# Generated state-space kernel, block-masked attention product, and routed LoRA feed-forward layer

A Trainium2 kernel in raw Bass, and a series of changes to it. Each change is traced through the code, then its result is given.

The 128 heads are cut into `TILES` = 16 tiles of `HT` = 8 heads by 16 channels, so each tile fills 128 partitions with rows of `L` = 1024. For each tile, tables of exponentials and sines are combined into `b_sb` and `v_sb`, multiplied on the PE into `turnp`, and turned into rows through `rows_out`; the attention product follows in `acc_a`, and the base and expert products in `acc_b`. The attention weights are masked and centred, these and the base weights are transposed, all weights are split into a high and a low part, and each of these products is the sum of three matmuls over these parts. The first two tiles are interleaved with this weight preparation, `steps` runs the following tiles, and the last tile is finished separately. Five engine programs run in one `nc.Block`, and hand-placed semaphores alone order them, including their turns on the eight PSUM banks of `acc_a`, `acc_b`, `turnp`, `small` and `xps`.

## The inputs

The reference program's inputs, by name, type and shape:

~~~text
x: float32 [16, 128, 64, 2]
L0_tok_log_dt: float32 [128, 2]
L0_tok_Lambda: float32 [64, 2]
L0_attn_weight: float32 [1024, 1024]
L0_attn_mask: int32 [1024, 1024]
L0_ffn_W_base: float32 [1024, 1024]
L0_ffn_b_base: float32 [1024]
L0_ffn_W_router: float32 [8, 1024]
L0_ffn_b_router: float32 [8]
L0_ffn_lora_A: float32 [8, 1024, 16]
L0_ffn_lora_B: float32 [8, 16, 1024]
~~~

## The kernel

This version passes the check below. Parts that the changes do not touch are left out, as marked.

~~~python
import concourse.bass as bass
from concourse import mybir
from contextlib import ExitStack
C, H, N, L = 16, 128, 64, 1024
E, R = 8, 16
P = 128
HT = P // C
TILES = H // HT
KC = L // P
HALF = 512
NA, NB1, NB0 = 8, 8, 16
NM = NA + NB0 + NB1
SA, SB0, SB1 = slice(0, NA), slice(NA, NA + NB0), slice(NA + NB0, NM)
CAT = E * R + E
NWT = L // P
LN_EPS, REC_EPS = 1e-5, 1e-7
K_ID, K_BLK, K_MUL, K_OFF, K_COL = 0, P, 2 * P, 2 * P + NM, 2 * P + 2 * NM
COL_G, COL_H, COL_S, COL_NS, COL_BX, COL_BY, COL_HALF, COL_BQ, COL_EPS = range(9)
K_ALL = K_COL + 9
ROUND = 12582912.0
TWO_PI = 6.28318500518798828125
INV_TWO_PI = 0.15915494309189535
LOG2E, LN2_HI, LN2_LO = 1.4426950408889634, 0.693359375, -2.12194440054690583e-4
DT_STEPS = 14
ROUNDS = (slice(0, 2 * HT), slice(2 * HT, H))
ARG_STEPS, Q_NORM, Q_STEPS = 2, 10, 12
# ... lines 27 to 43 left out
def build_vit_tower(nc, x, log_dt, lam, w_attn, mask, w_base, b_base, w_router, b_router, lora_a, lora_b,
                    consts, out):
    F, FR, I32, BF = mybir.dt.float32, mybir.dt.float32r, mybir.dt.int32, mybir.dt.bfloat16
    ALU, ACT, AX = mybir.AluOpType, mybir.ActivationFunctionType, mybir.AxisListType
    with ExitStack() as ctx:
        def sb(name, shape, dt=F):
            return ctx.enter_context(nc.sbuf_tensor(name, shape, dt))
        def sb_twice(raw_name, raw_shape, raw_dt, name, shape):
            with nc.sbuf_tensor(raw_name, raw_shape, raw_dt) as raw:
                pass
            return raw, sb(name, shape, FR)
        def ps(name, shape):
            return ctx.enter_context(nc.psum_tensor(name, shape, F))
        def sem(name):
            return ctx.enter_context(nc.semaphore(name))
        wa_raw, wa_lo = sb_twice("wa_raw", [P, NWT, L], F, "wa_lo", [P, NWT, KC, P])
        wb_raw, wb_lo = sb_twice("wb_raw", [P, NWT, L], F, "wb_lo", [P, NWT, KC, P])
        mask_raw, wb_hi = sb_twice("mask_raw", [P, NWT, L], I32, "wb_hi", [P, NWT, KC, P])
        wa_hi = sb("wa_hi", [P, NWT, KC, P], FR)
        wr_raw, wr = sb_twice("wr_raw", [P, KC, 2, CAT], F, "wr", [P, KC, 2, CAT])
        lb_raw, lb_lo = sb_twice("lb_raw", [P, L], F, "lb_lo", [P, L])
# ... lines 65 to 68 left out
        dt_k, dt_r, dt_p, dt_w = (sb(n, [P, 2]) for n in ("dt_k", "dt_r", "dt_p", "dt_w"))
        kst = sb("kst", [P, K_ALL])
        lam_sb = sb("lam_sb", [P, 2])
        dec, turn = sb("dec", [P, H]), sb("turn", [P, H])
# ... lines 73 to 99 left out
        cat = sb("cat", [P, CAT])
        wa_sum, wa_neg = sb("wa_sum", [P, NWT]), sb("wa_neg", [P, NWT])
        mask_sum = sb("mask_sum", [P, NWT, L // 32])
        acc_a = ps("acc_a", [P, L])
        acc_b = ps("acc_b", [P, L])
        turnp = ps("turnp", [P, L])
        small = ps("small", [P, HALF])
        xps = ps("xps", [P, HALF])
        consts_in, ldt_in, lam_in, bias_in, biasr_in, lora_in, lorb_in, rt_in, x_in = (sem(n) for n in (
            "consts_in", "ldt_in", "lam_in", "bias_in", "biasr_in", "lora_in", "lorb_in", "rt_in", "x_in"))
        wa_in = [sem(f"wa_in{j}") for j in range(NWT)]
        wb_in = [sem(f"wb_in{j}") for j in range(NWT)]
        mask_in = [sem(f"mask_in{j}") for j in range(NWT)]
        out_stored = [sem("out_stored0"), sem("out_stored1")]
        dt_step, dt_t, turn_step, arg_step, arg_a, arg_f = (sem(n) for n in (
# ... lines 115 to 117 left out
        mask_summed, blk_ready = sem("mask_summed"), sem("blk_ready")
        wa_masked, wa_mean, wa_centred, wa_t, wa_high, wa_copied, wa_low = (sem(n) for n in (
            "wa_masked", "wa_mean", "wa_centred", "wa_t", "wa_high", "wa_copied", "wa_low"))
        wa_low_direct, wa_mean_last, wa_centred_last = (sem(n) for n in (
            "wa_low_direct", "wa_mean_last", "wa_centred_last"))
        wb_t, wb_high, wb_low = (sem(n) for n in ("wb_t", "wb_high", "wb_low"))
        rt_t, rt_copied, cat_hi, cat_lo = (sem(n) for n in ("rt_t", "rt_copied", "cat_hi", "cat_lo"))
        lorb_hi, lorb_lo = sem("lorb_hi"), sem("lorb_lo")
        x_twice, w_ready, tab_chain, tab_exponent, tab_phase, tab_exp, tab_sin = (sem(n) for n in (
# ... lines 127 to 129 left out
        rows_out = nc.dram_tensor("rows_out", (4, 32, L), F, kind="Internal").ap()
        kt_ready, kt_hi, kt_lo, kt_turned, h1_in, h1_summed, h1_stat, h1_dev = (sem(n) for n in (
            "kt_ready", "kt_hi", "kt_lo", "kt_turned", "h1_in", "h1_summed", "h1_stat", "h1_dev"))
        attn_ready, rs1_chain, h2_ready, h2_mean, h2_centred, h2_square, h2_dev, rs2_chain = (sem(n) for n in (
            "attn_ready", "rs1_chain", "h2_ready", "h2_mean", "h2_centred", "h2_square", "h2_dev", "rs2_chain"))
# ... lines 135 to 138 left out
        mean_added = sem("mean_added")
        ident = kst[:, K_ID:K_ID + P]
        def col(i):
            return kst[:, K_COL + i:K_COL + i + 1]
        flat = lambda b: b[:, :, :, :].rearrange("p x y z -> p (x y z)")
        wa_rows = [wa_raw[:, j, :] for j in range(NWT)]
        wb_rows = [wb_raw[:, j, :] for j in range(NWT)]
        mask_rows = [mask_raw[:, j, :] for j in range(NWT)]
        rt_rows = E * KC
        rt_stage = hw_sb[0:rt_rows, :, :].rearrange("p e r -> p (e r)")
        cat_raw = wr_raw[:, :, 1, :]
        slot = [b[:, 2 * H * i:2 * H * (i + 1)].rearrange("p (s h) -> p s h", s=2)
                for b in (lb_raw, bias) for i in range(4)]
        def block_bank(j):
            bank = acc_a[:, HALF:L] if j % 2 else acc_a[:, 0:HALF] if j < NWT // 2 else small
            return bank[:, 0:L // 32]
        BY_POOL = (1, 3, 5)
        CENTRE_LAST = 4
        HK = KC // 2
        def raw_half(i):
            return wa_raw[:, i // 2, (i % 2) * HALF:(i % 2 + 1) * HALF]
        def half_bank(i):
            return acc_b[:, (i % 2) * HALF:(i % 2 + 1) * HALF]
        def raws(n):
            return sum(2 for j in BY_POOL if j < n // 2) + (n % 2 if n // 2 in BY_POOL else 0)
        def half_of(w, i):
            return w[:, i // 2, (i % 2) * HK:(i % 2 + 1) * HK, :].rearrange("p k n -> p (k n)")
        G, Q, HG = 4, 4, HT // 4
        kt_pairs = turnp[:, :].rearrange("p (g a x) -> p g a x", g=G, a=NA)
        v_second = turnp[:, :].rearrange("p (h a c) -> p h a c", h=HT, a=NA)
        def by_pair(v):
            return v[:, :, :].rearrange("p a (g x) -> p g a x", g=G)
        def turned_of(t):
            return tmp[:, :] if not later(t, 2) else flat(b_sb)
# ... lines 173 to 176 left out
        xy_1, pp_1, qq_1 = (two_h_n(spare[:, a:b], n) for a, b, n in (
            (HALF, HALF + 2 * HT * NA, NA), (HALF + 2 * HT * NA, HALF + 4 * HT * NA, NB1),
            (HALF + 4 * HT * NA, HALF + 4 * HT * NA + 2 * HT * NB0, NB0)))
        g_1, h_1 = (h_n(spare_lo[:, i * HT * (NA + NB0):(i + 1) * HT * (NA + NB0)], NA + NB0) for i in range(2))
        k_1 = h_n(spare_lo[:, 0:HT * NM], NM)
        a_1 = h_n(spare_lo[:, HALF:HALF + HT * NB1], NB1)
        x_v = x.rearrange("c (t h) n r -> t h c (n r)", h=HT)
        out_v = out.rearrange("c (t h) l -> t h c l", h=HT)
        lora_v = lora_a.rearrange("e (k p) r -> k p e r", p=P)
        LOOP = range(2, TILES - 4)
        def steps(eng, step):
            with eng.Fori(0, len(LOOP) // 2) as i:
                for u in range(2):
                    step(i * 2 + (LOOP.start + u), (LOOP.start + u) % 2)
            for t in range(LOOP.stop, TILES):
                step(t, t % 2)
        def whole(b):
            return b[:, :, :, :]
        def phases_of(t):
            return (u_1, k_1, g_1, h_1, a_1) if at(t, 1) else (u_t[:, :, :], k_t, g_t, h_t, a_t[:, :, :])
        def er_of(t):
            return er_1 if at(t, 1) else er_t[:, :, :]
        def sines_of(t):
            return (xy_1, pp_1, qq_1) if at(t, 1) else (whole(xy), whole(pp), whole(qq))
        def b_factors(t, i):
            _, p_, q_ = sines_of(t)
            return (p_[:, i].unsqueeze(3).to_broadcast([P, HT, NB1, NB0]),
                    q_[:, i].unsqueeze(2).to_broadcast([P, HT, NB1, NB0]))
        def b_terms(b):
            return b[:, :].rearrange("p (h x y) -> p h x y", h=HT, x=NB1)
        def real(t):
            return not isinstance(t, int) or 0 <= t < TILES
        def later(t, first):
            return not isinstance(t, int) or t >= first
        def at(t, n):
            return isinstance(t, int) and t == n
        def x2_of(t):
            return (x1_hi, x1_lo) if at(t, TILES - 1) else (x2_hi, x2_lo)
        def x1_of(t):
            return (x2_hi, x2_lo) if at(t, 0) else (x1_hi, x1_lo)
        block = ctx.enter_context(nc.Block())
        @block.sync
        def _(sp):
            def load_x(t):
                if later(t, 1):
                    sp.wait_ge(x_twice, t)
                sp.dma_start(xn[:, :, :].rearrange("p n r -> p (n r)"), x_v[t]).then_inc(x_in, 16)
            def k_rows(t):
                sp.wait_ge(kt_turned, t + 1)
                if at(t, 1):
                    sp.wait_ge(h2_ready, t)
                for q in range(Q):
                    sp.dma_start(rows_out[:, :, q * 256:(q + 1) * 256].rearrange("g r x -> r g x"),
                                 turned_of(t)[q * 32:(q + 1) * 32, :].rearrange("r (g x) -> r g x", g=G)).then_inc(k_out, 16)
                sp.wait_ge(k_out, (t + 1) * 16 * Q)
                sp.dma_start(h1[:, :], rows_out.rearrange("g r l -> (g r) l")).then_inc(h1_in, 16)
            sp.dma_start(ldt[:, :], log_dt).then_inc(ldt_in, 16)
            sp.dma_start(kst[:, :], consts).then_inc(consts_in, 16)
            for j in range(NWT):
                sp.dma_start(mask_rows[j], mask[j * P:(j + 1) * P, :]).then_inc(mask_in[j], 16)
                sp.dma_start(wa_rows[j], w_attn[j * P:(j + 1) * P, :]).then_inc(wa_in[j], 16)
            load_x(1)
            for j in range(NWT):
                sp.dma_start(wb_rows[j], w_base[j * P:(j + 1) * P, :]).then_inc(wb_in[j], 16)
            for k in range(KC):
                sp.dma_start(cat_raw[:, k, 0:E * R].rearrange("p (e r) -> p e r", e=E), lora_v[k]).then_inc(lora_in, 16)
            load_x(2)
            sp.dma_start(bias_r[:, :], b_router.partition_broadcast(P)).then_inc(biasr_in, 16)
            k_rows(0)
            k_rows(1)
            sp.wait_ge(q_ready, len(ROUNDS))
            sp.dma_start(lb_raw[:, :], lora_b.rearrange("e r l -> (e r) l")).then_inc(lorb_in, 16)
            sp.dma_start(bias[:, :], b_base.partition_broadcast(P)).then_inc(bias_in, 16)
            load_x(3)
            k_rows(2)
            load_x(4)
            def store(t, par, cols=slice(0, L)):
                sp.dma_start(out_v[t][:, :, cols], h2[par][:, cols]).then_inc(out_stored[par], 16)
            sp.wait_ge(out_ready, 1)
            store(0, 0)
            def step(t, par):
                if real(t + 3):
                    load_x(t + 3)
                if real(t + 1):
                    k_rows(t + 1)
                sp.wait_ge(out_ready, t)
                store(t - 1, 1 - par)
            steps(sp, step)
            for n in range(2):
                sp.wait_ge(out_ready, TILES + n)
                store(TILES - 1, 1, slice(n * HALF, (n + 1) * HALF))
            sp.wait_ge(out_stored[0], 8 * TILES)
            sp.wait_ge(out_stored[1], 8 * TILES + 16)
        @block.tensor
        def _(pe):
            def block_sums(j):
                pe.wait_ge(mask_summed, j + 1)
                if j >= 2:
                    pe.wait_ge(wa_masked, j - 1)
                pe.matmul(block_bank(j), kst[:, K_BLK:K_BLK + P], mask_sum[:, j, :],
                          start=True, stop=True).then_inc(blk_ready, 1)
            def dt_transposes():
                pe.wait_ge(consts_in, 16)
                pe.wait_ge(dt_step, DT_STEPS)
                for r in range(2):
                    mm = pe.transpose(small[:, r * P:(r + 1) * P], dt_p[:, r:r + 1].to_broadcast([P, P]), ident)
                mm.then_inc(dt_t, 1)
            def keep_clock(bank, n):
                for _ in range(n):
                    pe.matmul(bank[:, 2 * P:4 * P], ident, kst[:, 0:2 * P], start=True, stop=True)
            def wa_transposes(j):
                if j < CENTRE_LAST:
                    pe.wait_ge(wa_centred, j + 1)
                else:
                    pe.wait_ge(wa_centred_last, j + 1 - CENTRE_LAST)
                for i in (2 * j, 2 * j + 1):
                    if i >= 2:
                        pe.wait_ge(wa_high, i - 1)
                        if (i - 2) // 2 in BY_POOL:
                            pe.wait_ge(wa_copied, raws(i - 1))
                        else:
                            pe.wait_ge(wa_low_direct, i - 1 - raws(i - 1))
                    for k in range(HK):
                        every_eighth = wa_rows[j].rearrange("p (n k) -> p k n", k=KC)[:, i % 2 * HK + k, :]
                        mm = pe.transpose(half_bank(i)[:, k * P:(k + 1) * P], every_eighth, ident)
                    mm.then_inc(wa_t, 1)
            def wa_rows_ready(n):
                pe.wait_ge(wa_high, 2 * n)
                pe.wait_ge(wa_low, raws(2 * n) // 2)
                pe.wait_ge(wa_low_direct, 2 * n - raws(2 * n))
            def wb_half(i):
                j = i // 2
                if i >= 2:
                    pe.wait_ge(wb_high, i - 1)
                    pe.wait_ge(wb_low, i - 1)
                else:
                    pe.wait_ge(wa_high, 2 * NWT)
                    pe.wait_ge(wa_copied, raws(2 * NWT))
                    pe.wait_ge(wa_low_direct, 2 * NWT - raws(2 * NWT))
                pe.wait_ge(wb_in[j], 16)
                for k in range(HK):
                    c = (i % 2 * HK + k) * P
                    mm = pe.transpose(half_bank(i)[:, k * P:(k + 1) * P], wb_rows[j][:, c:c + P], ident)
                mm.then_inc(wb_t, 1)
            def x_transposes(t):
                pe.wait_ge(x_twice, t + 1)
                if later(t, 1):
                    pe.wait_ge(v_ready, t)
                for r in range(2):
                    mm = pe.transpose(xps[:, r * P:(r + 1) * P], xd[:, r, :, :].rearrange("p d n -> p (d n)"), ident)
                mm.then_inc(w_ready, 1)
            def k_transposed(t):
                pe.wait_ge(v_ready, t + 1)
                pe.wait_ge(b_ready, t + 1)
                if later(t, 1):
                    pe.wait_ge(kt_turned, t)
                for h in range(HT):
                    mm = pe.matmul(kt_pairs[:, h // HG, :, h % HG * C:(h % HG + 1) * C],
                                   b_sb[:, h, :, :].rearrange("p x y -> p (x y)"),
                                   v_sb[:, h, :, :], start=True, stop=True)
                mm.then_inc(kt_ready, 1)
            def h2_transposes(t, par):
                pe.wait_ge(h2_centred, t + 1)
                for k in range(KC):
                    mm = pe.transpose(turnp[:, k * P:(k + 1) * P], h2[par][:, k * P:(k + 1) * P], ident)
                mm.then_inc(h2t_ready, 1)
            def product_part(acc, n, a, w, k, first, last):
                cols = acc[:, n * HALF:(n + 1) * HALF].rearrange("p (j n) -> p j n", n=P)
                rows = w[:, n * HK:(n + 1) * HK, k, :] if k is not None else \
                    w[:, n * HALF:(n + 1) * HALF].rearrange("p (j n) -> p j n", n=P)
                return pe.matmul(cols, a, rows, start=first, stop=last)
            def product(acc, hi, lo, w_hi, w_lo, k, first, last, halves=(0, 1)):
                for a, w in ((hi, w_hi), (hi, w_lo), (lo, w_hi)):
                    for n in halves:
                        mm = product_part(acc, n, a, w, k, first and a is hi and w is w_hi, last and a is lo)
                return mm
            def first_attention(n, chunks, beside=None):
                for k in chunks:
                    mm = product(acc_a, x2_hi[:, k, :], x2_lo[:, k, :], wa_hi, wa_lo, k, k == 0, k == KC - 1, (n,))
                    if n == 1 and k == KC - 1:
                        mm.then_inc(attn_ready, 1)
                    if beside is not None and k in beside:
                        wb_half(beside[k])
            def lora_router(t):
                x_hi, x_lo = x2_of(t)
                for k in range(KC):
                    pe.matmul(small[:, 0:2 * CAT], x_hi[:, k, :], wr[:, k, :, :].rearrange("p s n -> p (s n)"),
                              start=k == 0, stop=False)
                    mm = pe.matmul(small[:, 0:CAT], x_lo[:, k, :], wr[:, k, 0, :], start=False, stop=k == KC - 1)
                mm.then_inc(cat_ready, 1)
            def gated_transpose(t):
                pe.wait_ge(hw_ready, t + 1)
                pe.transpose(small[:, 0:P], hw_sb[:, :, :].rearrange("p e r -> p (e r)"), ident).then_inc(hwt_ready, 1)
            def base(t, k, halves=(0, 1)):
                x_hi, x_lo = x2_of(t)
                product(acc_b, x_hi[:, k, :], x_lo[:, k, :], wb_hi, wb_lo, k, k == 0, False, halves)
            def experts(halves=(0, 1)):
                product(acc_b, hw_hi[:, :], hw_lo[:, :], lb_hi, lb_lo, None, False, True, halves).then_inc(ffn_ready, 1)
            def attention(t, k):
                mm = product(acc_a, x1_hi[:, k, :], x1_lo[:, k, :], wa_hi, wa_lo, k, k == 0, k == KC - 1)
                if k == KC - 1:
                    mm.then_inc(attn_ready, 1)
            def step(t, par):
                pe.wait_ge(kt_turned, t + 1)
                h2_transposes(t - 1, 1 - par)
                pe.wait_ge(kt_lo, t + 1)
                for k in range(KC):
                    attention(t, k)
                pe.wait_ge(h2t_lo, t)
                if real(t + 1):
                    k_transposed(t + 1)
                pe.wait_ge(hwt_lo, t - 1)
                lora_router(t - 1)
                pe.wait_ge(out_ready, t - 1)
                for k in range(KC):
                    if k == 2 and real(t + 2):
                        x_transposes(t + 2)
                    if k == KC // 2 and at(t, TILES - 1):
                        h2_transposes(t, par)
                    if k == KC - 3:
                        gated_transpose(t - 1)
                    base(t - 1, k)
                pe.wait_ge(hwt_lo, t)
                experts()
            dt_transposes()
            block_sums(0)
            block_sums(1)
            wa_transposes(0)
            x_transposes(0)
            block_sums(2)
            wa_transposes(1)
            block_sums(3)
            pe.wait_ge(wa_masked, 3)
            keep_clock(acc_a, 3)
            wa_transposes(2)
            block_sums(4)
            keep_clock(acc_a, 4)
            k_transposed(0)
            keep_clock(acc_a, 2)
            wa_transposes(3)
            block_sums(5)
            block_sums(6)
            block_sums(7)
            wa_transposes(4)
            x_transposes(1)
            keep_clock(acc_a, 6)
            wa_transposes(5)
            pe.wait_ge(kt_lo, 1)
            wa_rows_ready(NWT // 2)
            first_attention(0, range(0, 2))
            wa_transposes(6)
            first_attention(0, range(2, 4))
            wa_transposes(7)
            first_attention(0, range(4, 6))
            pe.wait_ge(rt_in, 16)
            pe.transpose(small[:, HALF - rt_rows:HALF], rt_stage, ident[0:rt_rows, 0:rt_rows]).then_inc(rt_t, 1)
            x_transposes(2)
            wb_half(0)
            wb_half(1)
            first_attention(0, range(6, KC))
            k_transposed(1)
            wa_rows_ready(NWT)
            first_attention(1, range(KC), {0: 2, 2: 3, 3: 4, 4: 5, 6: 6, 7: 7})
            pe.wait_ge(kt_turned, 2)
            keep_clock(turnp, 4)
            wb_half(8)
            keep_clock(turnp, 2)
            pe.wait_ge(h2_ready, 1)
            pe.wait_ge(kt_lo, 2)
            half = {1: 9, 2: 10, 3: 11, 4: 12, 5: 13, 6: 14}
            for k in range(KC):
                attention(1, k)
                if k == KC // 2 - 1:
                    pe.wait_ge(kt_turned, 2)
                    h2_transposes(0, 0)
                if k in half:
                    wb_half(half[k])
            wb_half(15)
            pe.wait_ge(h2t_lo, 1)
            pe.wait_ge(cat_lo, 1)
            lora_router(0)
            pe.wait_ge(wb_high, 2 * NWT)
            pe.wait_ge(wb_low, 2 * NWT)
            for k in range(KC):
                if k == KC // 2:
                    k_transposed(2)
                if k == KC - 3:
                    x_transposes(3)
                if k == KC - 2:
                    keep_clock(xps, 7)
                    gated_transpose(0)
                base(0, k)
            pe.wait_ge(lorb_lo, 1)
            pe.wait_ge(hwt_lo, 1)
            experts()
            steps(pe, step)
            pe.wait_ge(h2t_lo, TILES)
            pe.wait_ge(hwt_lo, TILES - 1)
            lora_router(TILES - 1)
            pe.wait_ge(out_ready, TILES - 1)
            for k in range(KC):
                base(TILES - 1, k, (0,))
            for k in range(KC // 2):
                base(TILES - 1, k, (1,))
            gated_transpose(TILES - 1)
            for k in range(KC // 2, KC):
                base(TILES - 1, k, (1,))
            pe.wait_ge(hwt_lo, TILES)
            experts((0,))
            experts((1,))
        @block.scalar
        def _(act):
            def q_tanh(r):
                hs = ROUNDS[r]
                act.wait_ge(arg_a, r + 1)
                act.activation(slot[5][:, :, hs], slot[1][:, :, hs], ACT.Tanh, scale=0.5).then_inc(tanh_done, 1)
            def q_sines(r):
                hs = ROUNDS[r]
                act.wait_ge(arg_f, r + 1)
                act.activation(slot[6][:, :, hs], slot[2][:, :, hs], ACT.Sin, scale=TWO_PI)
                act.activation(slot[7][:, :, hs], slot[2][:, :, hs], ACT.Sin, scale=TWO_PI / 2).then_inc(half_sines, 1)
            def wa_centre(j):
                act.wait_ge(wa_masked, j + 1)
                act.activation(wa_neg[:, j:j + 1], wa_sum[:, j:j + 1], ACT.Copy, scale=-1.0 / L).then_inc(wa_mean, 1)
                act.wait_ge(wa_mean, j + 1)
                act.activation(wa_rows[j], wa_rows[j], ACT.Identity, bias=wa_neg[:, j:j + 1]).then_inc(wa_centred, 1)
            def wa_copies(j):
                for i in (2 * j, 2 * j + 1):
                    act.wait_ge(wa_t, i + 1)
                    act.activation(half_of(wa_hi, i), half_bank(i), ACT.Copy).then_inc(wa_high, 1)
                if j in BY_POOL:
                    for i in (2 * j, 2 * j + 1):
                        act.activation(raw_half(i), half_bank(i), ACT.Copy).then_inc(wa_copied, 1)
            def wb_highs(i):
                act.wait_ge(wb_t, i + 1)
                if i == 0:
                    act.wait_ge(mask_summed, NWT)
                act.activation(half_of(wb_hi, i), half_bank(i), ACT.Copy).then_inc(wb_high, 1)
            def x_rows_twice(t):
                act.wait_ge(x_in, t * 16 + 16)
                if later(t, 1):
                    act.wait_ge(w_ready, t)
                for r in range(2):
                    op = act.activation(xd[:, r, :, :], xn[:, :, r].unsqueeze(1).to_broadcast([P, 2, N]), ACT.Copy)
                op.then_inc(x_twice, 1)
            def exponentials(t):
                act.wait_ge(tab_exponent, t + 1)
                act.activation(er_of(t), er_of(t), ACT.Exp).then_inc(tab_exp, 1)
            def sines(t):
                act.wait_ge(tab_phase, t + 1)
                if later(t, 2):
                    act.wait_ge(b_ready, 1 if at(t, 2) else t)
                u, _, g, h, a = phases_of(t)
                xy_, p_, q_ = sines_of(t)
                act.activation(xy_[:, 0], g[:, :, 0:NA], ACT.Sin, scale=-TWO_PI, bias=col(COL_BX))
                act.activation(xy_[:, 1], h[:, :, 0:NA], ACT.Sin, scale=col(COL_S), bias=col(COL_BY))
                act.activation(p_[:, 0], a, ACT.Sin, scale=-TWO_PI, bias=col(COL_HALF))
                act.activation(p_[:, 1], u[:, :, SB1], ACT.Sin, scale=col(COL_S))
                act.activation(q_[:, 0], g[:, :, NA:NA + NB0], ACT.Sin, scale=col(COL_S), bias=col(COL_BX))
                act.activation(q_[:, 1], h[:, :, NA:NA + NB0], ACT.Sin, scale=col(COL_NS), bias=col(COL_BQ))\
                    .then_inc(tab_sin, 1)
            def exp_and_sin(t):
                exponentials(t)
                sines(t)
            def k_high(t):
                act.wait_ge(kt_ready, t + 1)
                if later(t, 2):
                    act.wait_ge(attn_ready, t)
                act.activation(by_pair(x1_of(t)[0]), kt_pairs, ACT.Copy).then_inc(kt_hi, 1)
            def h2_centre(t, par):
                s = st2[:, par, :]
                act.wait_ge(h2_ready, t + 1)
                act.activation(s[:, 1:2], s[:, 0:1], ACT.Copy, scale=-1.0 / L).then_inc(h2_mean, 1)
                act.wait_ge(h2_mean, t + 1)
                act.activation(h2[par][:, :], h2[par][:, :], ACT.Identity, bias=s[:, 1:2]).then_inc(h2_centred, 1)
            def h2_deviation(t, par):
                s = st2[:, par, :]
                act.wait_ge(h2_centred, t + 1)
                act.activation(junk[:, :], h2[par][:, :], ACT.Square, accum_out=s[:, 2:3]).then_inc(h2_square, 1)
                act.wait_ge(h2_square, t + 1)
                act.activation(s[:, 3:4], s[:, 2:3], ACT.Sqrt, scale=1.0 / L, bias=col(COL_EPS)).then_inc(h2_dev, 1)
            def k_sum(t):
                act.wait_ge(h1_in, (t + 1) * 16)
                if later(t, 1):
                    act.wait_ge(rs1_chain, t * 4)
                act.activation(junk[:, :], h1[:, :], ACT.Copy, accum_out=st1[:, 0:1]).then_inc(h1_summed, 1)
            def k_deviation(t):
                act.wait_ge(h1_summed, t + 1)
                act.activation(st1[:, 1:2], st1[:, 0:1], ACT.Copy, scale=-1.0 / L).then_inc(h1_stat, 1)
                act.wait_ge(h1_stat, t * 2 + 1)
                act.activation(junk[:, :], h1[:, :], ACT.Square, bias=st1[:, 1:2], accum_out=st1[:, 2:3]).then_inc(h1_stat, 1)
                act.wait_ge(h1_stat, t * 2 + 2)
                act.activation(st1[:, 3:4], st1[:, 2:3], ACT.Sqrt, scale=1.0 / L, bias=col(COL_EPS)).then_inc(h1_dev, 1)
            def h2_high(t):
                act.wait_ge(h2t_ready, t + 1)
                act.activation(x2_of(t)[0][:, :, :].rearrange("p k n -> p (k n)"), turnp[:, :], ACT.Copy)\
                    .then_inc(h2t_hi, 1)
            def gated_high(t):
                act.wait_ge(hwt_ready, t + 1)
                act.activation(hw_hi[:, :], small[:, 0:P], ACT.Copy).then_inc(hwt_hi, 1)
            def step(t, par):
                act.wait_ge(ffn_ready, t - 1)
# ... lines 579 to 591 left out
            act.dma_start(xn[:, :, :].rearrange("p n r -> p (n r)"), x_v[0]).then_inc(x_in, 16)
            act.dma_start(rt_stage, w_router.rearrange("e (k p) -> (e k) p", p=P)).then_inc(rt_in, 16)
            act.wait_ge(ldt_in, 16)
            act.activation(junk[:, 0:1], ldt[:, 0:1], ACT.Exp)
# ... lines 596 to 640 left out
            h2_high(0)
            for i in range(13, 2 * NWT):
                wb_highs(i)
            k_sum(1)
# ... lines 645 to 659 left out
        def _(pool):
            def parameters(r):
                n = r * Q_STEPS
                def link(op):
                    nonlocal n
                    op.then_inc(qstep, 1)
                    n += 1
                    pool.wait_ge(qstep, n)
# ... lines 668 to 708 left out
            def table_b(t):
                pool.wait_ge(b_chain, t * 3 + 1)
                if t > 0:
                    pool.wait_ge(kt_ready, t)
                pool.wait_ge(v_chain, t * 4 + 3)
                pool.tensor_tensor(whole(b_sb), *b_factors(t, 0), ALU.mult).then_inc(b_chain, 1)
                pool.tensor_tensor(b_terms(h2[1]), *b_factors(t, 1), ALU.mult).then_inc(b_chain, 1)
                pool.wait_ge(b_chain, t * 3 + 3)
                pool.tensor_tensor(whole(b_sb), whole(b_sb), b_terms(h2[1]), ALU.add).then_inc(b_ready, 1)
            def wa_centre(j):
                pool.wait_ge(wa_masked, j + 1)
                pool.tensor_scalar(wa_neg[:, j:j + 1], wa_sum[:, j:j + 1], -1.0 / L, 0.0, ALU.mult, ALU.add)\
                    .then_inc(wa_mean_last, 1)
                pool.wait_ge(wa_mean_last, j + 1 - CENTRE_LAST)
                pool.tensor_scalar(wa_rows[j], wa_rows[j], 1.0, wa_neg[:, j:j + 1], ALU.mult, ALU.add)\
                    .then_inc(wa_centred_last, 1)
            def wa_lows(j):
                pool.wait_ge(wa_copied, raws(2 * j + 2))
                pool.tensor_tensor(wa_lo[:, j], wa_rows[j].rearrange("p (k n) -> p k n", n=P), wa_hi[:, j].bitcast(F),
                                   ALU.subtract).then_inc(wa_low, 1)
# ... lines 729 to 745 left out
            def add_bias(t, par):
                pool.wait_ge(h2t_ready, t + 1)
                pool.wait_ge(h2_dev, t + 1)
                pool.tensor_tensor(h2[par][:, :], h2[par][:, :], st2[:, par, 1:2].to_broadcast([P, L]), ALU.subtract)\
                    .then_inc(mean_added, 1)
                pool.wait_ge(mean_added, t + 1)
                pool.tensor_tensor(h2[par][:, :], h2[par][:, :], bias[:, :], ALU.add).then_inc(bias_added, 1)
            def step(t, par):
                add_bias(t - 1, 1 - par)
# ... lines 755 to 759 left out
        def _(dve):
            def chained(s, base):
                n = [base]
                def link(op):
                    op.then_inc(s, 1)
                    n[0] = n[0] + 1
                    dve.wait_ge(s, n[0])
                return link
# ... lines 768 to 781 left out
            def signs():
# ... lines 783 to 788 left out
                dve.wait_ge(turn_step, 2)
                dve.scalar_tensor_tensor(mul[:, :], kst[:, K_OFF:K_OFF + NM], neg_gt[:, 0:1], kst[:, K_MUL:K_MUL + NM],
                                         ALU.mult, ALU.add)
            def dec_and_turn():
                dve.wait_ge(dt_t, 1)
                dve.tensor_scalar(dec[:, :], small[:, 0:P], lam_sb[:, 0:1], None, ALU.mult)
                dve.tensor_scalar(turn[:, :], small[:, P:2 * P], lam_sb[:, 1:2], None, ALU.mult).then_inc(turn_step, 1)
                dve.wait_ge(turn_step, 3)
                dve.tensor_scalar(turn[:, :], turn[:, :], INV_TWO_PI, None, ALU.mult).then_inc(turn_step, 1)
                dve.wait_ge(turn_step, 4)
# ... lines 799 to 808 left out
            def reciprocal_of_tanh(r):
                hs = ROUNDS[r]
                dve.wait_ge(tanh_done, r + 1)
                dve.wait_ge(arg_f, r + 1)
                dve.tensor_scalar(slot[3][:, :, hs], slot[5][:, :, hs], -0.5, 0.5, ALU.mult, ALU.add).then_inc(tanh_step, 1)
                dve.wait_ge(tanh_step, r + 1)
                dve.reciprocal(slot[3][:, :, hs], slot[3][:, :, hs]).then_inc(tanh_reciprocal, 1)
            def reciprocal_of_norm(r):
                dve.wait_ge(qstep, r * Q_STEPS + Q_NORM)
                dve.reciprocal(slot[1][:, 1, ROUNDS[r]], slot[1][:, 0, ROUNDS[r]]).then_inc(norm_reciprocal, 1)
            def mask_sums(j):
                dve.wait_ge(mask_in[j], 16)
                dve.tensor_reduce(mask_sum[:, j, :], mask_rows[j].rearrange("p (k b) -> p k b", b=32), AX.X, ALU.add)\
                    .then_inc(mask_summed, 1)
            def wa_mask(j):
                dve.wait_ge(blk_ready, j + 1)
                dve.wait_ge(wa_in[j], 16)
                blocks = block_bank(j).unsqueeze(2).to_broadcast([P, L // 32, 32])
                rows = wa_rows[j].rearrange("p (k b) -> p k b", b=32)
                dve.scalar_tensor_tensor(rows, blocks, 0.0, rows, ALU.is_gt, ALU.mult, accum_out=wa_sum[:, j:j + 1])\
                    .then_inc(wa_masked, 1)
            def wa_lows(j):
                dve.wait_ge(wa_t, 2 * j + 2)
                for i in (2 * j, 2 * j + 1):
                    dve.wait_ge(wa_high, i + 1)
                    dve.tensor_tensor(half_of(wa_lo, i), half_bank(i), half_of(wa_hi, i).bitcast(F), ALU.subtract)\
                        .then_inc(wa_low_direct, 1)
            def wb_lows(i):
                dve.wait_ge(wb_high, i + 1)
                dve.wait_ge(wb_t, i + 1)
                dve.tensor_tensor(half_of(wb_lo, i), half_bank(i), half_of(wb_hi, i).bitcast(F), ALU.subtract)\
                    .then_inc(wb_low, 1)
            def over_j(v, n):
                return v.unsqueeze(2).to_broadcast([P, HT, n])
            def decay(t, s, n):
                return er_of(t)[:, :, s].unsqueeze(1).to_broadcast([P, 2, HT, n])
# ... lines 845 to 860 left out
                def q(v):
                    return v[:, heads].unsqueeze(1).unsqueeze(3).to_broadcast([P, 2, HT, NA])
# ... lines 863 to 873 left out
            def table_v(t):
                def w(r):
                    rows = xps[:, r * P:(r + 1) * P].rearrange("p (h c) -> p h c", c=C)
                    return rows.unsqueeze(2).to_broadcast([P, HT, NA, C])
                def u(i):
                    return u12[:, i].unsqueeze(3).to_broadcast([P, HT, NA, C])
# ... lines 880 to 884 left out
                if at(t, 1):
                    dve.wait_ge(kt_turned, t)
                if at(t, 2):
                    dve.wait_ge(h1_in, t * 16)
# ... lines 889 to 893 left out
            def decay_b(t):
                _, p_, q_ = sines_of(t)
                dve.wait_ge(tab_sin, t + 1)
                dve.wait_ge(tab_exp, t + 1)
                dve.tensor_tensor(p_, p_, decay(t, SB1, NB1), ALU.mult)
                dve.tensor_tensor(q_, q_, decay(t, SB0, NB0), ALU.mult).then_inc(b_chain, 1)
# ... lines 900 to 908 left out
            def k_low(t):
                dve.wait_ge(kt_hi, t + 1)
                hi, lo = x1_of(t)
                if at(t, 2):
                    dve.wait_ge(attn_ready, t)
                dve.tensor_tensor(by_pair(lo), kt_pairs, by_pair(hi).bitcast(F), ALU.subtract).then_inc(kt_lo, 1)
            def k_turn(t):
                if at(t, 1):
                    dve.wait_ge(h1_in, t * 16)
                dve.transpose(turned_of(t).rearrange("p (g x a) -> p g a x", g=G, a=NA), kt_pairs).then_inc(kt_turned, 1)
            def reciprocal_deviation(s, dev, s_chain, t):
                dve.wait_ge(dev, t + 1)
# ... lines 921 to 928 left out
            def attention_residual(t, par):
                dve.wait_ge(attn_ready, t + 1)
                dve.wait_ge(rs1_chain, t * 4 + 4)
                dve.scalar_tensor_tensor(h2[par][:, :], acc_a[:, :], st1[:, 4:5], h1[:, :], ALU.mult, ALU.add,
                                         accum_out=st2[:, par, 0:1]).then_inc(h2_ready, 1)
            def gates(t, par):
# ... lines 935 to 939 left out
                dve.wait_ge(rs2_chain, t * 4 + 4)
                link(dve.tensor_copy(cat[:, :], small[:, CAT:2 * CAT]))
                link(dve.tensor_tensor(cat[:, :], small[:, 0:CAT], cat[:, :], ALU.add))
                link(dve.scalar_tensor_tensor(z, cat[:, E * R:CAT], st2[:, par, 4:5], bias_r[:, :], ALU.mult, ALU.add))
                link(dve.tensor_tensor(gate[:, 0], z_j, z_i, ALU.is_ge))
# ... lines 945 to 953 left out
            def h2_low(t):
                dve.wait_ge(h2t_hi, t + 1)
                hi, lo = x2_of(t)
                dve.tensor_tensor(lo[:, :, :].rearrange("p k n -> p (k n)"), turnp[:, :],
                                  hi[:, :, :].bitcast(F).rearrange("p k n -> p (k n)"), ALU.subtract)\
                    .then_inc(h2t_lo, 1)
            def gated_low(t):
                dve.wait_ge(hwt_hi, t + 1)
                dve.tensor_tensor(hw_lo[:, :], small[:, 0:P], hw_hi[:, :].bitcast(F), ALU.subtract).then_inc(hwt_lo, 1)
            def result(t, par, cols=slice(0, L)):
                dve.wait_ge(bias_added, t + 1)
                h = h2[par][:, cols]
                dve.scalar_tensor_tensor(h, acc_b[:, cols], st2[:, par, 4:5], h, ALU.mult, ALU.add).then_inc(out_ready, 1)
            def h1_reciprocal(t):
                reciprocal_deviation(st1, h1_dev, rs1_chain, t)
            def h2_reciprocal(t, par):
                reciprocal_deviation(st2[:, par, :], h2_dev, rs2_chain, t)
# ... lines 971 to 1032 left out
            reciprocal_of_tanh(1)
            dve.wait_ge(rt_t, 1)
            dve.tensor_copy(cat_raw[:, :, E * R:CAT],
                            small[:, HALF - rt_rows:HALF].rearrange("p (e k) -> p k e", e=E)).then_inc(rt_copied, 1)
            wb_lows(0)
            wb_lows(1)
# ... lines 1039 to 1080 left out
            for n in range(2):
                dve.wait_ge(ffn_ready, TILES + n)
                result(TILES - 1, 1, slice(n * HALF, (n + 1) * HALF))
_INS = ['x', 'L0_tok_log_dt', 'L0_tok_Lambda', 'L0_attn_weight', 'L0_attn_mask', 'L0_ffn_W_base', 'L0_ffn_b_base',
        'L0_ffn_W_router', 'L0_ffn_b_router', 'L0_ffn_lora_A', 'L0_ffn_lora_B']
def kernel(**inputs):
# ... lines 1087 to 1095 left out
    for name, a in arrays.items():
        args.append(nc.dram_tensor(name, a.shape, _mybir.dt.from_np(a.dtype), kind="ExternalInput").ap())
    out = nc.dram_tensor("out", (C, H, L), _mybir.dt.float32, kind="ExternalOutput").ap()
# ... lines 1099 to 1101 left out
~~~

## The check

Each version is built for the chip and then run in the instruction-level simulator with its race detector on. The run must end, and the outputs must be finite and agree with the reference within bounds. A version can fail by a data race (a PSUM bank conflict among them), a semaphore race, a deadlock, NaN or inf, wrong values, a read of memory that it has not written, or a refusal by the build. The simulator fills memory that was never written with NaN and refuses most reads of bytes that still belong to an earlier tile.

## Change 1, to the kernel above

~~~diff
--- before.py
+++ after.py
@@ -419,7 +419,6 @@
             block_sums(7)
             wa_transposes(4)
             x_transposes(1)
-            keep_clock(acc_a, 6)
             wa_transposes(5)
             pe.wait_ge(kt_lo, 1)
             wa_rows_ready(NWT // 2)
@@ -437,10 +436,7 @@
             k_transposed(1)
             wa_rows_ready(NWT)
             first_attention(1, range(KC), {0: 2, 2: 3, 3: 4, 4: 5, 6: 6, 7: 7})
-            pe.wait_ge(kt_turned, 2)
-            keep_clock(turnp, 4)
             wb_half(8)
-            keep_clock(turnp, 2)
             pe.wait_ge(h2_ready, 1)
             pe.wait_ge(kt_lo, 2)
             half = {1: 9, 2: 10, 3: 11, 4: 12, 5: 13, 6: 14}
@@ -463,7 +459,6 @@
                 if k == KC - 3:
                     x_transposes(3)
                 if k == KC - 2:
-                    keep_clock(xps, 7)
                     gated_transpose(0)
                 base(0, k)
             pe.wait_ge(lorb_lo, 1)
~~~

The change removes four `keep_clock` runs, on `acc_a`, `turnp` (twice) and `xps`, and the `pe.wait_ge(kt_turned, 2)` ahead of the first `turnp` run. Two things are to be checked: whether `h2_transposes(0, 0)` writes `turnp` only after `kt_turned` reaches 2, and whether every column that the removed matmuls wrote is written by other work before anything reads it.

Between `k_transposed(1)` and `h2_transposes(0, 0)` the PE runs the `n` = 1 chunks of `first_attention` and `attention(1, k)`, which write `acc_a`, and `wb_half(2)` to `wb_half(10)`, which write `acc_b`. None of them touches `turnp`. At `k == KC // 2 - 1` a second `pe.wait_ge(kt_turned, 2)` stands directly before `h2_transposes(0, 0)`, and `pe.wait_ge(kt_lo, 2)` stands before the loop. The turn and the low part of tile 1 have therefore read `kt_pairs` before `turnp` is overwritten. The deleted wait guarded only deleted matmuls.

The removed matmuls wrote columns 256 to 511 and had no `then_inc`, so no count changes. In `acc_a`, `first_attention(0, ...)` writes columns 0 to 511, starting fresh at `k == 0`, and `attn_ready` rises only after `n == 1`, `k == KC - 1`. In `turnp`, `h2_transposes(0, 0)` writes eight chunks of 128 columns, all 1024, before `h2t_ready`. In `xps`, `x_transposes` fills columns 0 to 255 and `w(r)` slices by the same `r * P`; no printed reader takes the upper half.

Verdict: it passes the check.

Result: the version passed the check.

## Change 2, on top of change 1

~~~diff
--- before.py
+++ after.py
@@ -281,9 +281,9 @@
                 for r in range(2):
                     mm = pe.transpose(small[:, r * P:(r + 1) * P], dt_p[:, r:r + 1].to_broadcast([P, P]), ident)
                 mm.then_inc(dt_t, 1)
-            def keep_clock(bank, n):
+            def keep_clock(n):
                 for _ in range(n):
-                    pe.matmul(bank[:, 2 * P:4 * P], ident, kst[:, 0:2 * P], start=True, stop=True)
+                    pe.matmul(xps[:, 2 * P:4 * P], ident, kst[:, 0:2 * P], start=True, stop=True)
             def wa_transposes(j):
                 if j < CENTRE_LAST:
                     pe.wait_ge(wa_centred, j + 1)
@@ -406,19 +406,19 @@
             block_sums(2)
             wa_transposes(1)
             block_sums(3)
-            pe.wait_ge(wa_masked, 3)
-            keep_clock(acc_a, 3)
+            keep_clock(3)
             wa_transposes(2)
             block_sums(4)
-            keep_clock(acc_a, 4)
+            keep_clock(4)
             k_transposed(0)
-            keep_clock(acc_a, 2)
+            keep_clock(2)
             wa_transposes(3)
             block_sums(5)
             block_sums(6)
             block_sums(7)
             wa_transposes(4)
             x_transposes(1)
+            keep_clock(6)
             wa_transposes(5)
             pe.wait_ge(kt_lo, 1)
             wa_rows_ready(NWT // 2)
@@ -436,7 +436,9 @@
             k_transposed(1)
             wa_rows_ready(NWT)
             first_attention(1, range(KC), {0: 2, 2: 3, 3: 4, 4: 5, 6: 6, 7: 7})
+            keep_clock(4)
             wb_half(8)
+            keep_clock(2)
             pe.wait_ge(h2_ready, 1)
             pe.wait_ge(kt_lo, 2)
             half = {1: 9, 2: 10, 3: 11, 4: 12, 5: 13, 6: 14}
@@ -459,6 +461,7 @@
                 if k == KC - 3:
                     x_transposes(3)
                 if k == KC - 2:
+                    keep_clock(7)
                     gated_transpose(0)
                 base(0, k)
             pe.wait_ge(lorb_lo, 1)
~~~

The change points every `keep_clock` matmul at `xps[:, 2 * P:4 * P]`, drops the wait for `wa_masked` at 3, and puts back four runs. Two things are to be checked: whether the PE work after `block_sums(3)` is ordered behind `wa_mask(2)` wherever it must be, and whether `keep_clock` disturbs nothing that `x_transposes` leaves in `xps` for `table_v`.

`block_sums(2)` writes into the bank `acc_a[:, 0:HALF]`, where `wa_mask(2)` reads. No `keep_clock` matmul writes that bank now. `wa_transposes(2)` writes `acc_b` after `wa_centred` reaches 3, and `block_sums(4)` writes `small` after `wa_masked` reaches 3. `first_attention` returns to `acc_a` after both, so the dropped wait leaves nothing uncovered.

`xps` has `HALF` = 512 fp32 columns, 2048 bytes, exactly one bank. `x_transposes(0)` writes columns 0 to 255 and raises `w_ready` to 1; `table_v(0)` reads them through `w(r)` on the vector engine. The PE learns that this tile's table is done from `v_ready`, first awaited at 1 in `k_transposed(0)`. `keep_clock(3)` is issued ahead of that, has no wait on `v_ready`, and signals nothing a reader could await. The waits before it count the constants load, the `dt_step` links, mask sums, masks, centred rows, the doubled `x` rows and the parts of weight block 0; none of them counts `table_v(0)`.

Nothing printed therefore orders its writes of columns 256 to 511 of the bank with the reads of `table_v(0)`. The PSUM page of the Trainium skill says that disjoint columns give no protection: the chip does not arbitrate, and the read can return wrong data. `keep_clock(4)`, also before `k_transposed(0)`, repeats this later.

Verdict: it fails with a data race.

Result: the version failed with a data race.

~~~text
PsumBankConflict: PSUM bank conflict (core 0): DVE READ(xps) and the earlier PE WRITE(xps) both use PSUM bank 7, partitions 0-31, and nothing orders them: the earlier instruction is PE instruction #27 and engine DVE is only synchronized with PE instructions through #24. Two engines may not access one 2048-byte PSUM bank within the same 32-partition quadrant at the same time, reads included and whether or not their bytes overlap (here partitions 0-127 on PE and 0-127 on DVE): the bank is one single-ported RAM per partition and the hardware does not arbitrate. On trn2 the NEFF runs to completion and NRT reports TRAINIUM_NC_ERROR_TYPE_PSUM_COLLISION (NRT_EXEC_COMPLETED_WITH_ERR, code 1004), a colliding read can return corrupted data and a colliding Activation or DVE write is mostly dropped; measured for every pairing of a PE write, an Activation read or write and a DVE read or write in one block, clean across quadrants and across banks. Order the two with a semaphore wait, or put them on different banks. (neuron-cc's scheduler fences such pairs, in a pass concourse does not run; Tile serializes the accesses to each PSUM bank.)
[cut]
~~~

## Change 3, to the kernel above

~~~diff
--- before.py
+++ after.py
@@ -406,13 +406,9 @@
             block_sums(2)
             wa_transposes(1)
             block_sums(3)
-            pe.wait_ge(wa_masked, 3)
-            keep_clock(acc_a, 3)
             wa_transposes(2)
             block_sums(4)
-            keep_clock(acc_a, 4)
             k_transposed(0)
-            keep_clock(acc_a, 2)
             wa_transposes(3)
             block_sums(5)
             block_sums(6)
~~~

The change removes the first three `keep_clock` runs on `acc_a` and the `pe.wait_ge(wa_masked, 3)` before them. Two things are to be checked: whether each later PE write into a bank that `wa_mask(2)` or an earlier `wa_mask` reads waits for that read, and whether `first_attention` writes all of `acc_a[:, 2 * P:4 * P]` with a fresh start before `attention_residual` reads it.

`block_bank` gives blocks 0 and 2 the first bank of `acc_a`, the odd blocks its second bank, and blocks 4 and 6 `small`. `block_sums(j)` waits for `wa_masked` at `j - 1` from `j` = 2 on: block 2 waits for 1, block 3 for 2, block 5 for 4, block 6 for 5, block 7 for 6. Each count covers the previous reader of the same bank. The first bank is next written by the remaining `keep_clock(acc_a, 6)`, after the wait for 6, well past the 3 that `wa_mask(2)` produces. In between, `wa_transposes` writes `acc_b`, `k_transposed(0)` writes `turnp` and `x_transposes(1)` writes `xps`.

Columns 256 to 511 lie inside the `n` = 0 half. `first_attention(0, range(0, 2))` opens it at `k` = 0 with `start=True`, which, as the Trainium skill's PSUM page states, clears the written bits of the whole bank and overwrites. The 23 matmuls that follow cover all 512 columns, and no other `start` enters that bank meanwhile. `attention_residual` waits for `attn_ready`, raised after the `n` = 1 half ends, so it reads only attention sums.

Verdict: it passes the check.

Result: the version passed the check.

## Change 4, on top of change 1

~~~diff
--- before.py
+++ after.py
@@ -281,9 +281,6 @@
                 for r in range(2):
                     mm = pe.transpose(small[:, r * P:(r + 1) * P], dt_p[:, r:r + 1].to_broadcast([P, P]), ident)
                 mm.then_inc(dt_t, 1)
-            def keep_clock(bank, n):
-                for _ in range(n):
-                    pe.matmul(bank[:, 2 * P:4 * P], ident, kst[:, 0:2 * P], start=True, stop=True)
             def wa_transposes(j):
                 if j < CENTRE_LAST:
                     pe.wait_ge(wa_centred, j + 1)
@@ -400,19 +397,15 @@
                 experts()
             dt_transposes()
             block_sums(0)
+            wa_transposes(0)
             block_sums(1)
-            wa_transposes(0)
             x_transposes(0)
             block_sums(2)
             wa_transposes(1)
             block_sums(3)
-            pe.wait_ge(wa_masked, 3)
-            keep_clock(acc_a, 3)
             wa_transposes(2)
             block_sums(4)
-            keep_clock(acc_a, 4)
             k_transposed(0)
-            keep_clock(acc_a, 2)
             wa_transposes(3)
             block_sums(5)
             block_sums(6)
~~~

The change deletes `keep_clock` and its last three calls with the wait for `wa_masked` at 3, and issues `wa_transposes(0)` before `block_sums(1)`. Two things are to be checked: whether `wa_centred` can reach 1 when the PE has issued only `block_sums(0)`, and whether later PE writes to the banks of `block_bank` wait for the `wa_mask` calls that read them.

`wa_transposes(0)` waits only for `wa_centred` at 1; halves 0 and 1 skip the `i >= 2` waits. `wa_centre(0)` on the scalar engine raises it after `wa_masked` reaches 1. `wa_mask(0)` raises that after `blk_ready` at 1 and its load, and `block_sums(0)` gives the 1 after `mask_summed` at 1. The swap delays one signal, `blk_ready` at 2, whose waiter is `wa_mask(1)`. Masks are counted in index order, so `wa_mask(0)` never stands behind it. The chain closes without `block_sums(1)`.

Blocks 0 and 2 use the first bank of `acc_a`, odd blocks the second, blocks 4 and 6 `small`. `block_sums(2)`, `(3)`, `(5)`, `(6)` and `(7)` wait for `wa_masked` at 1, 2, 4, 5 and 6, each past the bank's previous reader. `wa_transposes(5)` waits for `wa_centred_last` at 2, hence `wa_masked` at 6, before `first_attention(0, ...)` takes the first bank. `wa_transposes(7)` needs `wa_centred_last` at 4, hence `wa_masked` at 8, before the `rt_stage` transpose takes `small` and `first_attention(1, ...)` the second bank.

Verdict: it passes the check.

Result: the version passed the check.

## Change 5, on top of change 4

~~~diff
--- before.py
+++ after.py
@@ -397,8 +397,8 @@
                 experts()
             dt_transposes()
             block_sums(0)
+            block_sums(1)
             wa_transposes(0)
-            block_sums(1)
             x_transposes(0)
             block_sums(2)
             wa_transposes(1)
@@ -416,23 +416,23 @@
             pe.wait_ge(kt_lo, 1)
             wa_rows_ready(NWT // 2)
             first_attention(0, range(0, 2))
+            block_sums(7)
+            first_attention(0, range(2, 3))
+            wa_transposes(5)
+            first_attention(0, range(3, 5))
             wa_transposes(6)
-            first_attention(0, range(2, 4))
+            first_attention(0, range(5, KC))
             wa_transposes(7)
-            first_attention(0, range(4, 6))
-            pe.wait_ge(rt_in, 16)
-            pe.transpose(small[:, HALF - rt_rows:HALF], rt_stage, ident[0:rt_rows, 0:rt_rows]).then_inc(rt_t, 1)
-            x_transposes(2)
             wb_half(0)
             wb_half(1)
-            first_attention(0, range(6, KC))
+            wa_rows_ready(NWT)
+            first_attention(1, range(0, 4), {1: 2, 3: 3})
+            x_transposes(2)
             k_transposed(1)
-            wa_rows_ready(NWT)
-            first_attention(1, range(KC), {0: 2, 2: 3, 3: 4, 4: 5, 6: 6, 7: 7})
-            wb_half(8)
+            first_attention(1, range(4, KC), {4: 4, 5: 5, 6: 6, 7: 7})
+            half = {0: 8, 1: 9, 2: 10, 3: 11, 4: 12, 5: 13, 6: 14, 7: 15}
             pe.wait_ge(h2_ready, 1)
             pe.wait_ge(kt_lo, 2)
-            half = {1: 9, 2: 10, 3: 11, 4: 12, 5: 13, 6: 14}
             for k in range(KC):
                 attention(1, k)
                 if k == KC // 2 - 1:
~~~

The change puts `block_sums(1)` before `wa_transposes(0)`, deletes the `rt_stage` transpose, adds `block_sums(7)` and `wa_transposes(5)` calls between `first_attention` chunks, and reschedules `wb_half`, `x_transposes(2)` and `k_transposed(1)`. Two things are to be checked: whether `blk_ready`, `wa_t` and `wb_t` rise exactly once per piece their consumers count, and whether `rt_t` reaches the 1 that the vector engine awaits.

The lines above the second hunk still issue `block_sums(7)` and `wa_transposes(5)`, so both now run twice. `wb_half(15)` sits in `half` and still follows the loop. `blk_ready` rises 9 times for 8 blocks, `wa_t` 18 times for 16 halves, `wb_t` 17 times for 16.

The first `wa_transposes(5)` raises `wa_t` to 11 with half 10 in `acc_b[:, 0:HALF]`. That releases the copy in `wa_copies(5)`, which waits for nothing else from the PE. The second call writes half 10 into the same bank again. Its waits for that bank's readers are `wa_high` at 9 and `wa_low_direct` at 5, which concern half 8 and were already passed; `wa_rows_ready(NWT // 2)` asks for `wa_high` at only 8. None counts the copy of half 10, which would be 11. The scalar read and the repeated PE write share a bank unordered.

`rt_t` has lost its only increment, so the vector engine would park at `dve.wait_ge(rt_t, 1)`. The race is met first: the second call repeats waits the first call satisfied, and `kt_lo` at 1 already preceded the deleted transpose.

Verdict: it fails with a data race.

Result: the version failed with a data race.

~~~text
PsumBankConflict: PSUM bank conflict (core 0): Activation READ(acc_b) and the earlier PE WRITE(acc_b) both use PSUM bank 2, partitions 0-31, and nothing orders them: the earlier instruction is PE instruction #84 and engine Activation is only synchronized with PE instructions through #66. Two engines may not access one 2048-byte PSUM bank within the same 32-partition quadrant at the same time, reads included and whether or not their bytes overlap (here partitions 0-127 on PE and 0-127 on Activation): the bank is one single-ported RAM per partition and the hardware does not arbitrate. On trn2 the NEFF runs to completion and NRT reports TRAINIUM_NC_ERROR_TYPE_PSUM_COLLISION (NRT_EXEC_COMPLETED_WITH_ERR, code 1004), a colliding read can return corrupted data and a colliding Activation or DVE write is mostly dropped; measured for every pairing of a PE write, an Activation read or write and a DVE read or write in one block, clean across quadrants and across banks. Order the two with a semaphore wait, or put them on different banks. (neuron-cc's scheduler fences such pairs, in a pass concourse does not run; Tile serializes the accesses to each PSUM bank.)
[cut]
~~~
